# A change to a kernel

A Trainium2 kernel in Tile for eight cores. Each change is traced through the code before it is run; then its result is given, and at the end why.

## The inputs

From the reference program:

~~~python
kernel_name = 'mk_flamingo_gated_d1_seqx_r4_1da69b'
~~~

The reference program's inputs, by name, type and shape, before any split over the cores:

~~~text
x: bfloat16 [4, 512, 512]
ctx_512: bfloat16 [4, 512, 128]
g_xattn: bfloat16 [1]
g_ffn: bfloat16 [1]
L0_xattn_W_k: bfloat16 [128, 128]
L0_xattn_b_k: bfloat16 [128]
L0_xattn_ln_gamma: bfloat16 [512]
L0_xattn_ln_beta: bfloat16 [512]
L0_ffn_gate_w: bfloat16 [512, 7]
L0_ffn_expert_bias: bfloat16 [7]
L0_ffn_shared_w1: bfloat16 [1, 512, 512]
L0_ffn_shared_w2: bfloat16 [1, 256, 512]
L0_ffn_routed_w1: bfloat16 [7, 512, 512]
L0_ffn_routed_w2: bfloat16 [7, 256, 512]
~~~

## The kernel

This version passes the check below.

~~~python
import concourse.bass as bass
import concourse.tile as tile
from concourse import mybir
from concourse.libnrt import PhysicalAddress, get_dma_mask_from_physical, logical_to_physical_core_id
F32 = mybir.dt.float32
BF16 = mybir.dt.bfloat16
ACT = mybir.ActivationFunctionType
ALU = mybir.AluOpType
AX = mybir.AxisListType
EN = mybir.EngineType
PSUM = bass.MemoryType.PSUM
GROUPS = [list(range(8))]
D = 512
C = 128
E = 8
CAP = 292
NT = 16
ROUNDS = 6
def input_shard_spec():
    return {
        "x": (("core_a", "core_b"), "hbm", None),
        "ctx_512": (("core_a", "core_b"), None, None),
    }
def kernel(tc, ins, outs):
    nc = tc.nc
    x_d = ins["x"]
    ctx_d = ins["ctx_512"]
    out = outs[0]
    with (
        tc.tile_pool(name="const", bufs=1) as cp,
        tc.tile_pool(name="big", bufs=1) as bp,
        tc.tile_pool(name="work", bufs=2) as wp,
    ):
        ctx_s = cp.tile([128, 4, C], BF16, name="ctx_s")
        wk_s = cp.tile([128, C], BF16, name="wk_s")
        x_s = cp.tile([128, 2, D], BF16, name="x_s")
        gam = cp.tile([128, D], BF16, name="gam")
        beta = cp.tile([128, D], BF16, name="beta")
        g12 = cp.tile([128, 2], BF16, name="g12")
        gw = cp.tile([128, 4, 7], BF16, name="gw")
        ebias = cp.tile([128, 7], BF16, name="ebias")
        w1 = [bp.tile([128, 4, D], BF16, name=f"w1_{e}") for e in range(E)]
        w2 = [bp.tile([128, 2, D], BF16, name=f"w2_{e}") for e in range(E)]
        order = [7, 0, 1, 2, 3, 4, 5, 6]
        def load_w2(engine, e):
            src = ins["L0_ffn_shared_w2"][0] if e == 7 else ins["L0_ffn_routed_w2"][e]
            engine.dma_start(out=w2[e][:], in_=src.rearrange("(k p) f -> p k f", p=128))
        with tc.manual_schedule(engines={EN.SP, EN.Activation}):
            nc.scalar.dma_start(out=wk_s[:], in_=ins["L0_xattn_W_k"][:, :])
            nc.sync.dma_start(out=ctx_s[:], in_=ctx_d[0].rearrange("(p c) f -> p c f", c=4))
            nc.sync.dma_start(out=x_s[:], in_=x_d[0].rearrange("(p t) f -> p t f", t=2))
            nc.sync.dma_start(out=g12[:, 0:1], in_=ins["g_xattn"][:].partition_broadcast(128))
            nc.sync.dma_start(out=gam[:], in_=ins["L0_xattn_ln_gamma"][:].partition_broadcast(128))
            nc.sync.dma_start(out=beta[:], in_=ins["L0_xattn_ln_beta"][:].partition_broadcast(128))
            nc.sync.dma_start(out=gw[:], in_=ins["L0_ffn_gate_w"][:, :].rearrange("(p c) e -> p c e", c=4))
            nc.sync.dma_start(out=g12[:, 1:2], in_=ins["g_ffn"][:].partition_broadcast(128))
            nc.sync.dma_start(out=ebias[:], in_=ins["L0_ffn_expert_bias"][:].partition_broadcast(128))
            for e in order:
                src = ins["L0_ffn_shared_w1"][0] if e == 7 else ins["L0_ffn_routed_w1"][e]
                nc.sync.dma_start(out=w1[e][:], in_=src.rearrange("(p c) f -> p c f", c=4))
        ident = cp.tile([128, 128], BF16, name="ident")
        identf = cp.tile([128, 128], F32, name="identf")
        sel = cp.tile([128, 7, 128], BF16, name="sel")
        lane = cp.tile([128, NT], BF16, name="lane")
        grid = cp.tile([128, NT], F32, name="grid")
        step1 = cp.tile([128, 1], F32, name="step1")
        junk3 = cp.tile([128, NT], F32, name="junk3")
        score = cp.tile([128, 2, 8], F32, name="score")
        lg = cp.tile([128, 2, 8], F32, name="lg")
        ones = cp.tile([128, 128], BF16, name="ones")
        negm = cp.tile([128, 1], BF16, name="negm")
        nhalf = cp.tile([128, 2], F32, name="nhalf")
        warm = cp.tile([128, 2], F32, name="warm")
        w8 = cp.tile([128, 256], BF16, name="w8")
        dum = cp.tile([128, D], BF16, name="dum")
        pieces = [(t, a, a + 256) for t in range(2) for a in (0, 256)]
        every = [bp.tile([128, 7, b - a], BF16, name=f"every{i}") for i, (t, a, b) in enumerate(pieces)]
        ob = [bp.tile([128, b - a], BF16, name=f"ob{i}") for i, (t, a, b) in enumerate(pieces)]
        sc = cp.tile([128, 256], F32, name="sc")
        t8 = cp.tile([8, 1], F32, name="t8")
        with tc.manual_schedule(engines={EN.Pool, EN.DVE, EN.Activation}):
            nc.vector.memset(dum[:], 0.0)
            nc.vector.memset(warm[:], 1.0)
            nc.scalar.activation(warm[:, 0:1], warm[:, 0:1], ACT.Exp)
            nc.gpsimd.memset(ident[:], 0.0)
            nc.gpsimd.affine_select(out=ident[:], in_=ident[:], compare_op=ALU.not_equal, fill=1.0,
                                    base=0, pattern=[[-1, 128]], channel_multiplier=1)
            nc.vector.memset(nhalf[:], -0.5)
            nc.vector.memset(ones[:], 1.0)
            nc.vector.memset(negm[:], -1.0 / D)
            nc.gpsimd.tensor_tensor(warm[:, 1:2], warm[:, 1:2], nhalf[:, 0:1], op=ALU.pow)
            nc.vector.memset(score[:], 0.0)
            nc.vector.memset(lg[:], -3.0e38)
            nc.gpsimd.tensor_copy(identf[:], ident[:])
            nc.gpsimd.iota(grid[:], pattern=[[1, NT]], base=1, channel_multiplier=0,
                           allow_small_or_imprecise_dtypes=True)
            nc.gpsimd.tensor_copy(sel[:], ident[:, 0:7].unsqueeze(2).to_broadcast([128, 7, 128]))
            nc.gpsimd.memset(w8[:], 0.0)
            with nc.allow_low_precision("zeros and ones"):
                nc.vector.tensor_reduce(lane[:], ident[:].rearrange("p (g j) -> p j g", j=NT), axis=AX.X, op=ALU.add)
            nc.vector.scalar_tensor_tensor(junk3[:], lane[:], 1.0, grid[:], op0=ALU.mult, op1=ALU.mult, accum_out=step1[:])
        x1 = cp.tile([128, 2, D], F32, name="x1")
        xhT = cp.tile([128, 4, 256], BF16, name="xhT")
        s8 = cp.tile([8, 256], F32, name="s8")
        kv = cp.tile([128, 4, C], BF16, name="kv")
        kvgT = cp.tile([128, D], BF16, name="kvgT")
        Cm = cp.tile([128, C], BF16, name="Cm")
        xT = cp.tile([128, 4, 256], BF16, name="xT")
        oT = cp.tile([128, 256], BF16, name="oT")
        ctxT = cp.tile([128, 4, 128], BF16, name="ctxT")
        wkT = cp.tile([128, C], BF16, name="wkT")
        negmean = cp.tile([128, 1], F32, name="negmean")
        th = cp.tile([128, 2], F32, name="th")
        st = cp.tile([128, 2, 6], F32, name="st")
        mv = cp.tile([128, 2, 2], F32, name="mv")
        epsv = cp.tile([128, 2], F32, name="epsv")
        mu = cp.tile([128, 2], F32, name="mu")
        nmu = cp.tile([128, 2], F32, name="nmu")
        tq = cp.tile([128, 1], F32, name="tq")
        s0 = cp.tile([128, 2], F32, name="s0")
        xm = cp.tile([128, 2, D], BF16, name="xm")
        base = cp.tile([128, 2, 7], F32, name="base")
        csum = cp.tile([128, 7], F32, name="csum")
        prod = cp.tile([128, 256], BF16, name="prod")
        vv = cp.tile([128, 2], F32, name="vv")
        r = cp.tile([128, 2], F32, name="r")
        rinv = cp.tile([128, 2], F32, name="rinv")
        diag = cp.tile([128, 2, 128], BF16, name="diag")
        eT = cp.tile([128, 4, 256], BF16, name="eT")
        ex = cp.tile([128, 2, D], BF16, name="ex")
        junk = cp.tile([128, 2, D], BF16, name="junk")
        junk2 = cp.tile([128, D], BF16, name="junk2")
        mx = cp.tile([128, 2], F32, name="mx")
        nb = cp.tile([128, 2], F32, name="nb")
        sm = cp.tile([128, 2], F32, name="sm")
        cf = cp.tile([128, 2], F32, name="cf")
        s1 = cp.tile([128, 2], F32, name="s1")
        s2 = cp.tile([128, 2], F32, name="s2")
        vr = cp.tile([128, 2], F32, name="vr")
        rs = cp.tile([128, 2], F32, name="rs")
        tmp = cp.tile([128, 2, 7], F32, name="tmp")
        top = cp.tile([128, 2, 8], F32, name="top")
        af = cp.tile([128, 2, 7], F32, name="af")
        lo = cp.tile([128, 1], F32, name="lo")
        tau = cp.tile([128, 1], F32, name="tau")
        nxt = cp.tile([128, 1], F32, name="nxt")
        dg = cp.tile([128, 2, 128], BF16, name="dg")
        dgc = cp.tile([128, 2, 128], BF16, name="dgc")
        rsb = cp.tile([128, 256], BF16, name="rsb")
        xuT = cp.tile([128, 4, 256], BF16, name="xuT")
        cmp = cp.tile([128, 256], BF16, name="cmp")
        cnt = cp.tile([128, 1], BF16, name="cnt")
        nn = cp.tile([128, 1], F32, name="nn")
        ge = cp.tile([128, NT], F32, name="ge")
        wb = cp.tile([128, 8, 256], BF16, name="wb")
        hT = [bp.tile([128, 2, 256], BF16, name=f"hT_{e}") for e in range(E)]
        with (
            tc.tile_pool(name="ps", bufs=1, space=PSUM) as ps,
            tc.collective(replica_groups=GROUPS, shared_outs=[sc[:], t8[:], *(ev[:] for ev in every)],
                          sems=3 + len(pieces)) as cc,
        ):
            def bank(shape, dtype, name, tag, bufs=1):
                return ps.tile(shape, dtype, name=name, tag=tag, bufs=bufs)
            def hbank(shape, dtype, name):
                return bank(shape, dtype, name, "h", 4)
            ps_d = bank([128, D], F32, "ps_d", "d")
            def keep_warm(n):
                for _ in range(n):
                    nc.tensor.matmul(ps_d[:], dum[:, 0:128], dum[:], start=True, stop=True)
            with tc.manual_schedule(engines={EN.PE, EN.DVE, EN.Activation, EN.Pool, EN.SP}):
                keep_warm(5)
                ps_wk = bank([128, 128], BF16, "ps_wk", "s")
                ps_ct = hbank([128, 4, 128], BF16, "ps_ct")
                ps_m = bank([128, 1], F32, "ps_m", "c")
                nc.tensor.transpose(ps_wk[:], wk_s[:], ident[:])
                for c in range(4):
                    nc.tensor.matmul(ps_m[:], ctx_s[:, c, :], negm[:], start=(c == 0), stop=(c == 3))
                for c in range(4):
                    nc.tensor.transpose(ps_ct[:, c, :], ctx_s[:, c, :], ident[:])
                nc.scalar.copy(wkT[:], ps_wk[:])
                nc.vector.tensor_copy(negmean[:], ps_m[:])
                nc.vector.tensor_scalar(ctxT[:], ps_ct[:], negmean[:], None, op0=ALU.add)
                ps_xTa = hbank([128, 2, 2, 128], BF16, "ps_xTa")
                ps_xTb = bank([128, 2, 2, 128], BF16, "ps_xTb", "s")
                ps_kva = hbank([128, 2, C], F32, "ps_kva")
                ps_kvb = hbank([128, 2, C], F32, "ps_kvb")
                for c in range(3):
                    for t in range(2):
                        nc.tensor.transpose((ps_xTa, ps_xTb)[c // 2][:, c % 2, t, :], x_s[:, t, c::4], ident[:])
                for c in range(4):
                    nc.tensor.matmul((ps_kva, ps_kvb)[c // 2][:, c % 2, :], ctxT[:, c, :], wkT[:], start=True, stop=True)
                for t in range(2):
                    nc.tensor.transpose(ps_xTb[:, 1, t, :], x_s[:, t, 3::4], ident[:])
                nc.vector.bn_stats(st[:, 0, :], x_s[:, 0, :])
                nc.scalar.copy(xT[:, 0:2, :], ps_xTa[:].rearrange("p c t i -> p c (t i)"))
                nc.vector.tensor_copy(kv[:, 0:2, :], ps_kva[:])
                nc.scalar.copy(kv[:, 2:4, :], ps_kvb[:])
                nc.scalar.copy(xT[:, 2:4, :], ps_xTb[:].rearrange("p c t i -> p c (t i)"))
                ps_C = bank([128, C], F32, "ps_C", "c")
                ps_o = bank([128, 256], F32, "ps_o", "o")
                ps_kvT = hbank([128, 4, 128], F32, "ps_kvT")
                for c in range(4):
                    nc.tensor.matmul(ps_C[:], kv[:, c, :], kv[:, c, :], start=(c == 0), stop=(c == 3))
                for c in range(4):
                    nc.tensor.matmul(ps_o[:], kv[:, c, :], xT[:, c, :], start=(c == 0), stop=(c == 3))
                nc.tensor.matmul(ps_kvT[:], wkT[:], ctxT[:], start=True, stop=True)
                nc.scalar.activation(th[:], g12[:], ACT.Exp, scale=2.0)
                nc.scalar.mul(Cm[:], ps_C[:], 1.0 / D)
                nc.vector.bn_stats(st[:, 1, :], x_s[:, 1, :])
                nc.vector.tensor_scalar(th[:], th[:], 1.0, None, op0=ALU.add)
                for t in range(2):
                    nc.vector.bn_aggr(mv[:, t, :], st[:, t, :])
                nc.vector.reciprocal(th[:], th[:])
                nc.vector.tensor_scalar(epsv[:], mv[:, :, 1], 1e-5, 1e-6 * D, op0=ALU.add, op1=ALU.mult)
                nc.vector.tensor_scalar(th[:], th[:], -2.0, 1.0, op0=ALU.mult, op1=ALU.add)
                nc.vector.tensor_copy(oT[:], ps_o[:])
                ps_Co = bank([128, 256], F32, "ps_Co", "o")
                ps_xg = bank([128, 3, 8], F32, "ps_xg", "s")
                ps_V = bank([128, 2], F32, "ps_V", "c")
                nc.tensor.matmul(ps_Co[:], Cm[:], oT[:], start=True, stop=True)
                keep_warm(1)
                nc.vector.scalar_tensor_tensor(mu[:], th[:, 0:1].to_broadcast([128, 2]), 1.0 / D, mv[:, :, 0],
                                               op0=ALU.mult, op1=ALU.add)
                nc.vector.tensor_scalar(tq[:], th[:, 0:1], th[:, 0:1], 1.0 / (D * D), op0=ALU.mult, op1=ALU.mult)
                nc.vector.tensor_scalar(nmu[:], mu[:], -1.0, None, op0=ALU.mult)
                for t in range(2):
                    nc.scalar.activation(xm[:, t, :], x_s[:, t, :], ACT.Identity, bias=nmu[:, t:t + 1])
                nc.vector.tensor_tensor(prod[:], ps_Co[:], oT[:], op=ALU.mult)
                for t in range(2):
                    nc.tensor.matmul(ps_V[:, t:t + 1], prod[:, t * 128:(t + 1) * 128], ones[:, 0:1], start=True, stop=True)
                nc.vector.tensor_tensor(vv[:], ps_V[:], epsv[:], op=ALU.add)
                nc.gpsimd.tensor_tensor(r[:], vv[:], nhalf[:], op=ALU.pow)
                nc.vector.tensor_tensor(kvgT[:].rearrange("k (p c) -> k c p", c=4), ps_kvT[:],
                                        gam[:].rearrange("k (p c) -> k c p", c=4), op=ALU.mult)
                keep_warm(2)
                for t in range(2):
                    for c in range(4):
                        nc.tensor.matmul(ps_xg[:, t, 0:7], xT[:, c, t * 128:(t + 1) * 128], gw[:, c, :],
                                         start=(c == 0), stop=(c == 3))
                for c in range(4):
                    nc.tensor.matmul(ps_xg[:, 2, 0:7], ones[:], gw[:, c, :], start=(c == 0), stop=(c == 3))
                ps_t = [hbank([128, D], F32, f"ps_t{t}") for t in range(2)]
                for t in range(2):
                    nc.tensor.matmul(ps_t[t][:], oT[:, t * 128:(t + 1) * 128], kvgT[:], start=True, stop=False)
                nc.vector.tensor_scalar(s0[:], mv[:, :, 1], tq[:], 1e-5, op0=ALU.add, op1=ALU.add)
                nc.vector.tensor_copy(csum[:], ps_xg[:, 2, 0:7])
                nc.vector.tensor_tensor(rinv[:], vv[:], r[:], op=ALU.mult)
                for t in range(2):
                    nc.vector.tensor_scalar(diag[:, t, :], ident[:], rinv[:, t:t + 1], None, op0=ALU.mult)
                for t in range(2):
                    nc.tensor.matmul(ps_t[t][:], diag[:, t, :], beta[:], start=False, stop=True)
                keep_warm(4)
                for t in range(2):
                    nc.vector.scalar_tensor_tensor(base[:, t, :], csum[:], nmu[:, t:t + 1], ps_xg[:, t, 0:7],
                                                   op0=ALU.mult, op1=ALU.add)
                for t in range(2):
                    nc.vector.tensor_reduce(mx[:, t:t + 1], ps_t[t][:], axis=AX.X, op=ALU.max)
                    nc.vector.scalar_tensor_tensor(nb[:, t:t + 1], mx[:, t:t + 1], -1.0, r[:, t:t + 1],
                                                   op0=ALU.mult, op1=ALU.mult)
                ps_e = bank([128, 2, 4, 128], BF16, "ps_e", "o")
                ps_g = bank([128, 2, 8], F32, "ps_g", "c")
                ps_s = bank([8, 256], F32, "ps_s", "s")
                ps_h = [[hbank([128, 2, 128], F32, f"ps_h{t}{j}") for j in range(2)] for t in range(2)]
                def part_x(t, j):
                    for c in range(2):
                        nc.tensor.matmul(ps_h[t][j][:, c, :], xm[:, t, 2 * j + c::4], ident[:], start=(c == 0), stop=False)
                def part_e(t):
                    for j in range(2):
                        for c in range(2):
                            nc.tensor.matmul(ps_h[t][j][:, c, :], ex[:, t, 2 * j + c::4], dgc[:, t, :],
                                             start=False, stop=(c == 1))
                def put(engine, t, j):
                    dst = xuT[:, 2 * j:2 * j + 2, t * 128:(t + 1) * 128]
                    if engine is nc.scalar:
                        engine.copy(dst, ps_h[t][j][:])
                    else:
                        engine.tensor_copy(dst, ps_h[t][j][:])
                part_x(0, 0)
                part_x(0, 1)
                for t in range(2):
                    nc.scalar.activation(ex[:, t, :], ps_t[t][:], ACT.Exp, bias=nb[:, t:t + 1], scale=r[:, t:t + 1],
                                         accum_out=sm[:, t:t + 1])
                    for c in range(4):
                        nc.tensor.transpose(ps_e[:, t, c, :], ex[:, t, c::4], ident[:])
                    if t == 0:
                        part_x(1, 0)
                    else:
                        part_x(1, 1)
                    nc.vector.reciprocal(cf[:, t:t + 1], sm[:, t:t + 1])
                    nc.vector.tensor_tensor(cf[:, t:t + 1], cf[:, t:t + 1], th[:, 0:1], op=ALU.mult)
                    nc.vector.tensor_scalar(dgc[:, t, :], ident[:], cf[:, t:t + 1], None, op0=ALU.mult)
                    if t == 0:
                        part_e(0)
                    nc.vector.scalar_tensor_tensor(junk2[:], ex[:, t, :], 2.0 / D, xm[:, t, :],
                                                   op0=ALU.mult, op1=ALU.mult, accum_out=s1[:, t:t + 1])
                put(nc.scalar, 0, 0)
                put(nc.scalar, 0, 1)
                nc.scalar.activation(junk[:, 0, :], ex[:, 0, :], ACT.Square, scale=D ** -0.5, accum_out=s2[:, 0:1])
                ph = {}
                for half in range(2):
                    ph[half] = hbank([128, 2, 256], F32, "ph")
                    for j in range(8):
                        if half == 0 and j == 6:
                            part_e(1)
                            put(nc.vector, 1, 0)
                            put(nc.scalar, 1, 1)
                        f, c = divmod(j, 4)
                        col = (2 * (1 - half) + f) * 128
                        nc.tensor.matmul(ph[half][:, f, 0:128], w1[7][:, c, col:col + 128], xuT[:, c, 0:128],
                                         start=(c == 0), stop=(c == 3))
                nc.scalar.activation(junk[:, 1, :], ex[:, 1, :], ACT.Square, scale=D ** -0.5, accum_out=s2[:, 1:2])
                for t in range(2):
                    nc.vector.scalar_tensor_tensor(vr[:, t:t + 1], s2[:, t:t + 1], cf[:, t:t + 1], s1[:, t:t + 1],
                                                   op0=ALU.mult, op1=ALU.add)
                    nc.vector.scalar_tensor_tensor(vr[:, t:t + 1], vr[:, t:t + 1], cf[:, t:t + 1], s0[:, t:t + 1],
                                                   op0=ALU.mult, op1=ALU.add)
                nc.gpsimd.tensor_tensor(rs[:], vr[:], nhalf[:], op=ALU.pow)
                for t in range(2):
                    nc.scalar.copy(eT[:, :, t * 128:(t + 1) * 128], ps_e[:, t])
                def gates(t):
                    for c in range(4):
                        nc.tensor.matmul(ps_g[:, t, 0:7], eT[:, c, t * 128:(t + 1) * 128], gw[:, c, :],
                                         start=(c == 0), stop=(c == 3))
                    nc.vector.scalar_tensor_tensor(tmp[:, t, :], ps_g[:, t, 0:7], cf[:, t:t + 1], base[:, t, :],
                                                   op0=ALU.mult, op1=ALU.add)
                def norm():
                    ps_r = bank([128, 256], F32, "ps_r", "d")
                    for t in range(2):
                        nc.vector.tensor_scalar(dg[:, t, :], ident[:], rs[:, t:t + 1], None, op0=ALU.mult)
                        nc.tensor.matmul(ps_r[:, t * 128:(t + 1) * 128], ones[:], dg[:, t, :], start=True, stop=True)
                    nc.scalar.copy(rsb[:], ps_r[:])
                    for t in range(2):
                        nc.vector.scalar_tensor_tensor(lg[:, t, 0:7], tmp[:, t, :], rs[:, t:t + 1], ebias[:],
                                                       op0=ALU.mult, op1=ALU.add)
                    nc.scalar.activation(af[:], lg[:, :, 0:7], ACT.Exp, scale=-1.0)
                    for t in range(2):
                        nc.vector.max(top[:, t, :], lg[:, t, :])
                    nc.vector.tensor_tensor(xhT[:], xuT[:], rsb[:].unsqueeze(1).to_broadcast([128, 4, 256]), op=ALU.mult)
                    nc.vector.tensor_scalar(af[:], af[:], 1.0, None, op0=ALU.add)
                    nc.vector.reciprocal(af[:], af[:])
                    for t in range(2):
                        nc.vector.scalar_tensor_tensor(score[:, t, 0:7], lg[:, t, 0:7], top[:, t, 1:2], af[:, t, :],
                                                       op0=ALU.is_ge, op1=ALU.mult)
                    nc.vector.memset(lo[:], 0.0)
                    nc.vector.tensor_scalar(tau[:], step1[:], 1.0 / 16, None, op0=ALU.mult)
                    nc.vector.tensor_scalar(nxt[:], step1[:], 1.0 / 256, None, op0=ALU.mult)
                def resid(t):
                    nc.vector.scalar_tensor_tensor(x1[:, t, :], ex[:, t, :], cf[:, t:t + 1], x_s[:, t, :],
                                                   op0=ALU.mult, op1=ALU.add)
                def count_above():
                    with nc.allow_low_precision("counts to 256 are exact in bf16"):
                        nc.vector.tensor_scalar(cmp[:], sc[:], tau[:], 0.0, op0=ALU.is_ge, op1=ALU.add, accum_out=cnt[:])
                def scale_by_std(q):
                    e = order[q]
                    nc.vector.tensor_tensor(hT[e][:], hT[e][:], rsb[:].unsqueeze(1).to_broadcast([128, 2, 256]),
                                            op=ALU.mult)
                def gate_up(q):
                    up = pc[q] if q < E - 1 else ph[1]
                    nc.vector.tensor_tensor(hT[order[q]][:], up[:], sg[q][:], op=ALU.mult)
                def weigh(e):
                    nc.vector.tensor_tensor(hT[e][:], hT[e][:], wb[:, e:e + 1, :].to_broadcast([128, 2, 256]),
                                            op=ALU.mult)
                def spread(j):
                    n = min(2, 7 - 2 * j)
                    ps_w = bank([128, 2, 256], F32, "ps_w", "sc"[j % 2])
                    for i in range(n):
                        nc.tensor.matmul(ps_w[:, i, :], sel[:, 2 * j + i, :], w8[:], start=True, stop=True)
                    nc.scalar.copy(wb[:, 2 * j:2 * j + n, :], ps_w[:, 0:n, :])
                RAW = 2
                GATE = [16, 20]
                NORM = 24
                TABLE = 27
                SEND = 36
                COUNT = [54, 63, 72, 81, 90, 99]
                WEIGHT = 112
                SPREAD = [116, 118, 121, 124]
                sg, pc = {}, {}
                step = 1.0 / 16
                for k in range(16 * E):
                    q, i = divmod(k, 16)
                    e, half = order[q], i // 8
                    if k in GATE:
                        gates(GATE.index(k))
                    if k == NORM:
                        norm()
                    if k == TABLE:
                        nc.scalar.activation(warm[:, 0:1], warm[:, 0:1], ACT.Silu)
                        for x in range(RAW):
                            nc.vector.tensor_tensor(sg[x][:], sg[x][:], rsb[:].unsqueeze(1).to_broadcast([128, 2, 256]),
                                                    op=ALU.mult)
                            nc.scalar.activation(sg[x][:], sg[x][:], ACT.Silu)
                    if k == SEND:
                        for t in range(2):
                            nc.tensor.transpose(ps_s[:, t * 128:(t + 1) * 128], score[:, t, :], identf[:])
                        nc.vector.tensor_copy(s8[:], ps_s[:])
                        inc = cc.remote_dma_broadcast_einops(
                            sc[:], s8[:].unsqueeze(1).to_broadcast([8, 16, 256]), remote_sem=cc.sems[0],
                            rearrange="R S q k -> S (R q) k")
                        cc.wait_inc(cc.sems[0], inc, acquire=[sc[:]])
                        nc.gpsimd.memset(w2[order[0]][:, 0, 0:1], 0.0)
                        for x in order:
                            load_w2(nc.sync, x)
                        resid(0)
                        count_above()
                    if k in COUNT:
                        n = COUNT.index(k)
                        ps_c = bank([128, NT], F32, "ps_c", "c")
                        nc.tensor.matmul(ps_c[:], cnt[:].to_broadcast([128, 128]), lane[:], start=True, stop=True)
                        nc.vector.tensor_scalar(ge[:], ps_c[:], float(CAP), 0.0, op0=ALU.is_ge, op1=ALU.add,
                                                accum_out=nn[:])
                        if n < ROUNDS - 1:
                            nc.vector.scalar_tensor_tensor(tau[:], nn[:], step, nxt[:], op0=ALU.mult, op1=ALU.add)
                            count_above()
                        nc.vector.scalar_tensor_tensor(lo[:], nn[:], step, lo[:], op0=ALU.mult, op1=ALU.add)
                        step /= 16
                        if n < ROUNDS - 2:
                            nc.vector.scalar_tensor_tensor(nxt[:], step1[:], step / 16, lo[:], op0=ALU.mult, op1=ALU.add)
                        if n == ROUNDS - 1:
                            inc = cc.remote_dma_broadcast_einops(
                                t8[:], lo[0:1, :], remote_sem=cc.sems[1], repeat="R p f -> S (R p) f")
                            cc.wait_inc(cc.sems[1], inc, acquire=[t8[:]])
                    if k % 16 == 6 and k > 32:
                        gate_up(k // 16 - 2)
                        if k // 16 - 2 < RAW:
                            scale_by_std(k // 16 - 2)
                    if k == WEIGHT:
                        resid(1)
                        nc.vector.scalar_tensor_tensor(w8[0:8, :], s8[:], t8[:], s8[:], op0=ALU.is_ge, op1=ALU.mult)
                    if k in SPREAD:
                        spread(SPREAD.index(k))
                    if i % 8 == 0 and q > 0:
                        ph[half] = hbank([128, 2, 256], F32, "ph")
                    src = xuT if q < RAW else xhT
                    sl = slice(0 if q else 128, 256)
                    f, c = divmod(i % 8, 4)
                    col = (2 * (1 - half) + f) * 128
                    nc.tensor.matmul(ph[half][:, f, sl], w1[e][:, c, col:col + 128], src[:, c, sl],
                                     start=(c == 0), stop=(c == 3))
                    if i == 7:
                        sg[q] = wp.tile([128, 2, 256], BF16, name="sg", bufs=4)
                        if q < RAW:
                            nc.scalar.copy(sg[q][:], ph[0][:])
                        else:
                            nc.scalar.activation(sg[q][:], ph[0][:], ACT.Silu)
                    if i == 15:
                        if q == E - 1:
                            break
                        pc[q] = wp.tile([128, 2, 256], BF16, name="pc", bufs=4)
                        nc.scalar.copy(pc[q][:], ph[1][:])
                gate_up(E - 2)
                for e in range(5):
                    weigh(e)
                gate_up(E - 1)
                for e in range(5, 7):
                    weigh(e)
            o_v = out[:, :, :].rearrange("b (h p t) f -> t p (b h) f", h=2, t=2)
            for i, (t, a, b) in enumerate(pieces):
                ps_out = bank([128, b - a], F32, f"ps_out{i}", "od"[i]) if i < 2 else hbank([128, b - a], F32, f"ps_out{i}")
                for n, e in enumerate(order):
                    for k in range(2):
                        nc.tensor.matmul(ps_out[:], hT[e][:, k, t * 128:(t + 1) * 128], w2[e][:, k, a:b],
                                         start=(n == 0 and k == 0), stop=(n == 7 and k == 1))
                nc.vector.scalar_tensor_tensor(ob[i][:], ps_out[:], th[:, 1:2], x1[:, t, a:b],
                                               op0=ALU.mult, op1=ALU.add)
            sent = cc.sems[2 + len(pieces)]
            for arm in tc.SwitchCoreId([EN.Pool, EN.SP], n=256):
                rank = arm.logical % 8
                first = arm.logical - rank
                phys = [logical_to_physical_core_id(first + q, arm.node_id_4, trn_type="TRN2") for q in range(8)]
                masks = [get_dma_mask_from_physical(q, phys[0]) for q in phys]
                count = [bin(m).count("1") for m in masks]
                pa = PhysicalAddress.from_phys(phys[0])
                for i, (t, a, b) in enumerate(pieces):
                    if rank:
                        cc.remote_dma(every[i][:, rank - 1, :], ob[i][:], remote_sem=cc.sems[2 + i], local_sem=sent,
                                      pid=pa.pnc, routing_id=pa.rid, dma_engine_mask=masks[rank])
                    else:
                        nc.sync.dma_start(out=o_v[t][:, 0, a:b], in_=ob[i][:])
                        cc.wait_inc(cc.sems[2 + i], sum(count[1:]), acquire=[every[i][:]])
                        nc.sync.dma_start(out=o_v[t][:, 1:8, a:b], in_=every[i][:])
                if rank:
                    cc.wait_inc(sent, len(pieces) * count[rank], acquire_for_writing=[o[:] for o in ob],
                                block_collective=True)
~~~

## The check

Each version is built for the chip and then run in the instruction-level simulator with its race detector on. The run must end, and the outputs must be finite and agree with the reference within bounds. A version can fail by a data race, a semaphore race, a deadlock, NaN or inf, wrong values, a read of memory that it has not written, or a refusal by the build. The simulator fills memory that was never written with NaN and refuses most reads of bytes that still belong to an earlier tile. Tile gives a tile its slot at its first write; tiles of one tag take their slots in the order in which the code first writes them, while other ready work may be reordered; a deadlock over slots is found when the kernel is built. The race detector takes semaphore waits and drains, with what follows from them, as order. Queue order serves between TensorE's matmuls and transposes, except in the row-tile case below; on another engine it does not order a compute instruction's write after an earlier compute instruction's read, whatever the distance. It also counts as data races, when nothing orders them, two engines on one PSUM bank and 32-partition quadrant, reads included; two matmuls from different row tiles of one tiling mode into one bank and quadrant; and two Pool instructions in which different Q7 cores both read or both write the same 16 partitions, the cores being counted from each operand's start partition. A wait on an engine's compute instruction covers its earlier compute instructions. Most reads of SBUF or PSUM bytes last written under another tensor's name are refused, padding included.

## Change 1, to the kernel above

~~~diff
--- before.py
+++ after.py
@@ -291,8 +291,10 @@
                     nc.vector.tensor_scalar(dgc[:, t, :], ident[:], cf[:, t:t + 1], None, op0=ALU.mult)
                     if t == 0:
                         part_e(0)
-                    nc.vector.scalar_tensor_tensor(junk2[:], ex[:, t, :], 2.0 / D, xm[:, t, :],
+                    nc.gpsimd.scalar_tensor_tensor(junk2[:], ex[:, t, :], 2.0 / D, xm[:, t, :],
                                                    op0=ALU.mult, op1=ALU.mult, accum_out=s1[:, t:t + 1])
+                nc.vector.scalar_tensor_tensor(junk[:, 1, :], ex[:, 1, :], 1.0 / D, ex[:, 1, :],
+                                               op0=ALU.mult, op1=ALU.mult, accum_out=s2[:, 1:2])
                 put(nc.scalar, 0, 0)
                 put(nc.scalar, 0, 1)
                 nc.scalar.activation(junk[:, 0, :], ex[:, 0, :], ACT.Square, scale=D ** -0.5, accum_out=s2[:, 0:1])
@@ -308,7 +310,6 @@
                         col = (2 * (1 - half) + f) * 128
                         nc.tensor.matmul(ph[half][:, f, 0:128], w1[7][:, c, col:col + 128], xuT[:, c, 0:128],
                                          start=(c == 0), stop=(c == 3))
-                nc.scalar.activation(junk[:, 1, :], ex[:, 1, :], ACT.Square, scale=D ** -0.5, accum_out=s2[:, 1:2])
                 for t in range(2):
                     nc.vector.scalar_tensor_tensor(vr[:, t:t + 1], s2[:, t:t + 1], cf[:, t:t + 1], s1[:, t:t + 1],
                                                    op0=ALU.mult, op1=ALU.add)
@@ -324,20 +325,20 @@
                     nc.vector.scalar_tensor_tensor(tmp[:, t, :], ps_g[:, t, 0:7], cf[:, t:t + 1], base[:, t, :],
                                                    op0=ALU.mult, op1=ALU.add)
                 def norm():
+                    for t in range(2):
+                        nc.vector.scalar_tensor_tensor(lg[:, t, 0:7], tmp[:, t, :], rs[:, t:t + 1], ebias[:],
+                                                       op0=ALU.mult, op1=ALU.add)
+                    nc.scalar.activation(af[:], lg[:, :, 0:7], ACT.Exp, scale=-1.0)
                     ps_r = bank([128, 256], F32, "ps_r", "d")
                     for t in range(2):
                         nc.vector.tensor_scalar(dg[:, t, :], ident[:], rs[:, t:t + 1], None, op0=ALU.mult)
                         nc.tensor.matmul(ps_r[:, t * 128:(t + 1) * 128], ones[:], dg[:, t, :], start=True, stop=True)
                     nc.scalar.copy(rsb[:], ps_r[:])
                     for t in range(2):
-                        nc.vector.scalar_tensor_tensor(lg[:, t, 0:7], tmp[:, t, :], rs[:, t:t + 1], ebias[:],
-                                                       op0=ALU.mult, op1=ALU.add)
-                    nc.scalar.activation(af[:], lg[:, :, 0:7], ACT.Exp, scale=-1.0)
-                    for t in range(2):
                         nc.vector.max(top[:, t, :], lg[:, t, :])
-                    nc.vector.tensor_tensor(xhT[:], xuT[:], rsb[:].unsqueeze(1).to_broadcast([128, 4, 256]), op=ALU.mult)
                     nc.vector.tensor_scalar(af[:], af[:], 1.0, None, op0=ALU.add)
                     nc.vector.reciprocal(af[:], af[:])
+                    nc.vector.tensor_tensor(xhT[:], xuT[:], rsb[:].unsqueeze(1).to_broadcast([128, 4, 256]), op=ALU.mult)
                     for t in range(2):
                         nc.vector.scalar_tensor_tensor(score[:, t, 0:7], lg[:, t, 0:7], top[:, t, 1:2], af[:, t, :],
                                                        op0=ALU.is_ge, op1=ALU.mult)
@@ -367,11 +368,12 @@
                         nc.tensor.matmul(ps_w[:, i, :], sel[:, 2 * j + i, :], w8[:], start=True, stop=True)
                     nc.scalar.copy(wb[:, 2 * j:2 * j + n, :], ps_w[:, 0:n, :])
                 RAW = 2
-                GATE = [16, 20]
-                NORM = 24
-                TABLE = 27
-                SEND = 36
-                COUNT = [54, 63, 72, 81, 90, 99]
+                GATE = [16, 17]
+                NORM = 22
+                TABLE = 30
+                SEND = 34
+                RAWS = 35
+                COUNT = [50, 60, 70, 80, 90, 100]
                 WEIGHT = 112
                 SPREAD = [116, 118, 121, 124]
                 sg, pc = {}, {}
@@ -385,6 +387,7 @@
                         norm()
                     if k == TABLE:
                         nc.scalar.activation(warm[:, 0:1], warm[:, 0:1], ACT.Silu)
+                    if k == RAWS:
                         for x in range(RAW):
                             nc.vector.tensor_tensor(sg[x][:], sg[x][:], rsb[:].unsqueeze(1).to_broadcast([128, 2, 256]),
                                                     op=ALU.mult)
@@ -400,7 +403,6 @@
                         nc.gpsimd.memset(w2[order[0]][:, 0, 0:1], 0.0)
                         for x in order:
                             load_w2(nc.sync, x)
-                        resid(0)
                         count_above()
                     if k in COUNT:
                         n = COUNT.index(k)
@@ -423,8 +425,10 @@
                         gate_up(k // 16 - 2)
                         if k // 16 - 2 < RAW:
                             scale_by_std(k // 16 - 2)
+                        if n == ROUNDS - 1:
+                            resid(0)
+                            resid(1)
                     if k == WEIGHT:
-                        resid(1)
                         nc.vector.scalar_tensor_tensor(w8[0:8, :], s8[:], t8[:], s8[:], op0=ALU.is_ge, op1=ALU.mult)
                     if k in SPREAD:
                         spread(SPREAD.index(k))
~~~

### Trace

1. The diff, hunk by hunk.
 - `junk2`/`s1` product: `nc.vector.scalar_tensor_tensor` becomes `nc.gpsimd.scalar_tensor_tensor`, reading `ex`, `xm` and writing `junk2`, `s1`.
 - A new Vector `scalar_tensor_tensor` writes `junk[:, 1, :]` and `s2[:, 1:2]` from `ex[:, 1, :]` twice, and the Scalar Square that wrote them is removed.
 - `norm()`: the `lg` writes and the `af` Exp move ahead of `ps_r` (tag "d"), and the `xhT` product moves after the reciprocal of `af`.
 - Constants: `GATE = [16, 17]`, `NORM = 22`, `TABLE = 30`, `SEND = 34`, new `RAWS = 35`, `COUNT = [50, 60, 70, 80, 90, 100]`.
 - The `sg[x]` scaling and Silu move from k == TABLE to k == RAWS.
 - `resid(0)` leaves the SEND block and `resid(1)` leaves the WEIGHT block. Both now stand under `if n == ROUNDS - 1:` inside `if k % 16 == 6 and k > 32:`.

2. Pool product. Operands `ex[:, t, :]`, `xm[:, t, :]` and `junk2` are bf16 tiles in SBUF, and `s1` is F32 in SBUF. No operand is in PSUM, so the Trainium skill's rule that GpSimd cannot touch PSUM (page "PSUM — Partial Sum Buffer") is kept. `EN.Pool` is in the engine list of the manual schedule. `junk2` is written at t=0 and t=1 by the same engine over the same partitions, each core on its own 16, and dependency tracking covers the write after write. Whether this opcode with `accum_out` is accepted by the Pool builder is not decided by the printed lines: the Pool calls elsewhere are `memset`, `affine_select`, `tensor_tensor`, `tensor_copy` and `iota`. It stays open as a possible refusal.

3. The new Vector square-sum. Value: sum of `ex*ex/D`, which equals the removed `ACT.Square` with `scale=D ** -0.5`, since (ex·D^-0.5)² = ex²/D. `ex[:, 1, :]` is written by the Exp activation at t=1, earlier in the code. Output `s2[:, 1:2]` is read by the `vr` instructions later. The neighbour `s2[:, 0:1]` comes from the Scalar Square, in other bytes. The removed activation was the only other writer of `junk[:, 1, :]`, and nothing reads `junk`. Values close.

4. `norm()` reorder. Does `lg` read something not yet written? `tmp` comes from `gates(0)` and `gates(1)`, now at k=16 and 17, before k=22; `rs` from the Pool pow before the loop; `ebias` by DMA. `af` Exp follows both `lg` writes. `top` reads `lg` after them. `xhT` reads `rsb`, whose copy is still earlier. `score` reads `lg`, `top`, `af`, all earlier. `xhT` is first read by a matmul when `src = xuT if q < RAW else xhT` takes q=2, k=32, after k=22. Column 7 of `lg` keeps the -3.0e38 memset. Closed.

5. `ps_r` on tag "d". The earlier holder is `ps_d`, whose last use is `keep_warm(4)`. The reorder inside `norm()` does not touch another allocation of "d" before `ps_out1`. Closed.

6. `gates(1)` at k=17 rather than 20. `ps_g` (tag "c") and `eT` are complete in code order before the loop. Both groups use columns of one bank with `start` on c == 0: group t=0 finishes its four matmuls before t=1 begins, so the clearing of bits over the bank, as the same page states for `first_mm`, breaks no open group, and the data of t=0 stays. `ps_g` is read by Vector after t=0 while t=1 writes the bank; tracked as one tile by the scheduler, which serializes same-bank pairs. Closed.

7. RAWS = 35. `sg[0]` is made at k=7 (q=0, i=7) and `sg[1]` at k=23 (q=1, i=7), both before 35. `sg[2]` is made at k=39. The tag has `bufs=4`, so three are live at k=39. The first `gate_up` is at k=38, reading `sg[0]` after its Silu at 35. `rsb` is written at 22. Closed.

8. SEND = 34 and COUNT. `score` is written at 22. `ps_s` tag "s" is used at 34. At k=50 `ps_c` is allocated on "c", after `ps_g`'s last reader at 17. COUNT ends at 100; the `t8` wait follows; `w8` at 112 reads `t8`. SPREAD starts at 116. `step`, `tau`, `lo`, `nxt` follow the same chain of six rounds. Closed.

9. The moved residual. The lines as changed read:
 `if k % 16 == 6 and k > 32:` / `gate_up(k // 16 - 2)` / ... / `if n == ROUNDS - 1:` / `resid(0)` / `resid(1)`.
 The new `if` is indented like `gate_up`, so it belongs to the `k % 16 == 6` block and not to the `if k in COUNT:` block, where `n = COUNT.index(k)` stands. The trips that enter are k = 38, 54, 70, 86, 102, 118.

10. Which `n` does k=38 read? Assignments to `n` in the body of `kernel`: `n = COUNT.index(k)`, executed first at k=50; and `for n, e in enumerate(order)`, after the loop. The others belong to inner scopes: `keep_warm(n)` has its own parameter, `spread(j)` has its own `n = min(...)`, and `n=256` is a keyword argument. The comprehensions before the loop use `e`, `i`, `t`, `a`, `b` and have their own scope. No module-level `n` exists, and would not serve, since assignment in the function makes the name local to `kernel`.

11. Does any trip before k=38 bind it? COUNT is [50, 60, 70, 80, 90, 100]; 0 to 37 contain none of them. `GATE.index(k)` is passed straight as an argument and binds nothing. So at k=38, after `gate_up(0)` and `scale_by_std(0)`, evaluating `n == ROUNDS - 1` raises an unbound local variable error in Python. This occurs while the kernel is being traced, on every run, before any scheduling.

12. Could the intended behaviour have held otherwise? At k=54, n=0; at 70, n=2 (COUNT runs first in the same trip); at 86, n=3; at 102 and 118, n=5. So the residuals would be written twice with identical values, which is harmless but never reached.

13. Weighing. The certain fault is the unbound `n` at k=38, raised during construction. The open Pool question of step 2 would also stop the build if it went badly, in the same class. The hazards of ordering examined in steps 4 to 8 close, and deadlock over slots or races would be found only after tracing completes. The forecast is that the build does not produce a kernel.

Verdict before the run: the build refuses it (chance of passing: 2 in 100).

### Result

The version was refused by the build.

~~~text
ValueError: I-404: Engine Pool is invalid for TensorScalarPtr instruction. Must be DVE. A scalar_tensor_tensor runs only on the Vector engine (DVE), and the compiler refuses the program. Use nc.vector.scalar_tensor_tensor
~~~

## Trying a fix

The message, I-404, refuses a `scalar_tensor_tensor` on engine Pool and allows it only on DVE. Only the `junk2`/`s1` product calls it through `nc.gpsimd`, a line of the change. Step 2 left this open. Both trips of its loop come before the `k` loop, so the refusal came before the second fault, which steps 10 and 11 name: at k=38 `n` is unbound, since `COUNT` starts at 50. This repair keeps the product and its `accum_out` on an engine that takes the instruction, so Vector as the message says, and runs both residuals once where `n` is bound. The `n == ROUNDS - 1` branch of the `COUNT` block, k=100, does that: `x1` is complete before the output, after the search as the change intends.

~~~diff
--- before.py
+++ after.py
@@ -292,5 +292,5 @@
                     if t == 0:
                         part_e(0)
-                    nc.gpsimd.scalar_tensor_tensor(junk2[:], ex[:, t, :], 2.0 / D, xm[:, t, :],
+                    nc.vector.scalar_tensor_tensor(junk2[:], ex[:, t, :], 2.0 / D, xm[:, t, :],
                                                    op0=ALU.mult, op1=ALU.mult, accum_out=s1[:, t:t + 1])
                 nc.vector.scalar_tensor_tensor(junk[:, 1, :], ex[:, 1, :], 1.0 / D, ex[:, 1, :],
@@ -422,11 +422,10 @@
                                 t8[:], lo[0:1, :], remote_sem=cc.sems[1], repeat="R p f -> S (R p) f")
                             cc.wait_inc(cc.sems[1], inc, acquire=[t8[:]])
+                            resid(0)
+                            resid(1)
                     if k % 16 == 6 and k > 32:
                         gate_up(k // 16 - 2)
                         if k // 16 - 2 < RAW:
                             scale_by_std(k // 16 - 2)
-                        if n == ROUNDS - 1:
-                            resid(0)
-                            resid(1)
                     if k == WEIGHT:
                         nc.vector.scalar_tensor_tensor(w8[0:8, :], s8[:], t8[:], s8[:], op0=ALU.is_ge, op1=ALU.mult)
~~~

No `scalar_tensor_tensor` is left on Pool, and `n` is read only below its assignment in the `COUNT` block. Each residual is written once, from `ex`, `cf` and `x_s`, which nothing rewrites, and the wait for `t8` does not touch it. The remaining risk lies in the moved positions of `norm()`, `RAWS` and `SEND`. Their producers precede them, and four `sg` slots suffice, so a pass is likely. Chance of passing: 90 in 100.

The patched version passed the check.

The run confirms that the build accepts the product on Vector and that the remaining hunks pass with both residuals at k=100; on a chip the patched version was not run. The patch cures the fault. It gives up the product's place on Pool. A guard `if k // 16 == 6:` at the old place, which holds at k=102 alone, would by the code also have served the residuals; it was not run. The engine edit and the move of the residuals were not tested apart.

## Why change 1 failed

The rule comes from the build's message: a `scalar_tensor_tensor` is taken by the Vector engine alone, wherever its operands lie. Before the change every such call stood on `nc.vector`, which protected these lines. The second fault, found in the code and not reached by the run, has a rule of Python: a name assigned in a function is local to it and cannot be read before its first assignment. The residuals were safe before because they stood under `k == SEND` and `k == WEIGHT` and read no `n`.

On a chip. The build refuses this version, so no program exists and nothing reaches a chip.

The trace in hindsight. The first fault in order was weighed second. Step 2 left the Pool call "open as a possible refusal", a fair doubt that the result settles. Step 11's "This occurs while the kernel is being traced, on every run" is false: the Pool call stands before the k loop and stopped the build first. Step 6's "`ps_g` (tag "c") and `eT` are complete in code order before the loop" is false for `ps_g`, which `gates` first writes at k=16. Step 7's "three are live at k=39" is false in code order: `gate_up(0)` last reads `sg[0]` at 38, which leaves two. Step 10's list of comprehension names leaves out `j` and `ev`, which changes nothing for `n`. The reasoning of steps 9 and 10 on the unbound `n` holds from the code, though no run reached it; the patched version removes that read.

To carry over. When a `scalar_tensor_tensor` moves off `nc.vector`, check the opcode's engine before its operands: by the message it runs only on the Vector engine.
